# A change to a kernel

A Trainium2 kernel in raw Bass. Each change is traced through the code before it is run; then its result is given, and at the end why.

## The inputs

From the reference program:

~~~python
kernel_name = 'mk_prb_d1_jaxref_r8_616b84'
~~~

The reference program's inputs, by name, type and shape:

~~~text
L0_attn_x: float32 [4, 512, 128]
L0_attn_w_qkv: float32 [384, 128]
L0_attn_w_proj: float32 [128, 128]
L0_attn_b_proj: float32 [128]
L0_attn_rel_bias_table: float32 [32, 16]
L0_ffn_q_nw: float32 [255, 128]
L0_ffn_q_nb: float32 [255]
L0_ffn_q_w1: float32 [256, 128, 16]
L0_ffn_q_b1: float32 [256, 16]
L0_ffn_q_w2: float32 [256, 16, 128]
L0_ffn_q_b2: float32 [256, 128]
L0_ffn_k_nw: float32 [255, 128]
L0_ffn_k_nb: float32 [255]
L0_ffn_k_w1: float32 [256, 128, 16]
L0_ffn_k_b1: float32 [256, 16]
L0_ffn_k_w2: float32 [256, 16, 128]
L0_ffn_k_b2: float32 [256, 128]
L0_ffn_v_nw: float32 [255, 128]
L0_ffn_v_nb: float32 [255]
L0_ffn_v_w1: float32 [256, 128, 16]
L0_ffn_v_b1: float32 [256, 16]
L0_ffn_v_w2: float32 [256, 16, 128]
L0_ffn_v_b2: float32 [256, 128]
L0_ffn_f_nw: float32 [255, 128]
L0_ffn_f_nb: float32 [255]
L0_ffn_f_w1: float32 [256, 128, 16]
L0_ffn_f_b1: float32 [256, 16]
L0_ffn_f_w2: float32 [256, 16, 128]
L0_ffn_f_b2: float32 [256, 128]
~~~

## The kernel

This version passes the check below. Parts that the changes do not touch are left out, as marked.

~~~python
from contextlib import ExitStack
import concourse.bass as bass
from concourse import mybir
F32 = mybir.dt.float32
F32R = mybir.dt.float32r
BF16 = mybir.dt.bfloat16
I32 = mybir.dt.int32
ALU = mybir.AluOpType
ACT = mybir.ActivationFunctionType
X = mybir.AxisListType.X
P = 128
NB, NS = 4, 512
KT = NS // P
NT = NB * KT
H, D = 16, 8
HG = 4
HR = P // HG
NG = H // HG
# ... lines 19 to 21 left out
STRIP = 2 * NS - P
LEAVES, LW, NODES = 256, 16, 256
LB = P // LW
BLK = LEAVES // LB
TILES = NT + BLK
GT = 4
LOGIT_BANKS = (2, 3, 4, 5, 6, 7, 0, 1)
GROUPS = TILES // GT
GPS = GROUPS // NG
NTREE = 3
TF = 3
ROW = P + 1
WROW = 2 * P + 1
U = HG * KT
LAG = 4
SLOTS = U + LAG
WEIGH_AT = 5
STAGES = [(0, "x0"), (2, "h0"), (4, "m0"), (5, "x1"), (6, "y0"), (8, "h1"), (10, "m1"), (11, "x2"), (12, "y1"),
# ... lines 40 to 46 stand in the diff
FG = 6
F_PE = "x0 x1 h0 m0 x2 h1 m1 x3 y0 h2 m2 x4 y1 h3 m3 x5 y2 h4 m4 y3 h5 m5 y4 y5".split()
F_DVE = "x0 x1 x2 m0 x3 m1 y0 x4 m2 y1 x5 m3 y2 m4 y3 m5 y4 y5".split()
QK_AT = (1, 3, 5, 7, 9, 11, 13, 15)
ATT_TILES, ATT_FROM = (0, 5, 5, 6), (0, 2, 2, 0)
# ... lines 52 to 56 left out
def window(kt):
    return max(0, P * kt - SAT), min(NS, P * kt + P + SAT)
# ... lines 59 to 63 left out
def build(nc, x, wq, wk, wv, wp, bp, table, onehot, cf, cb, nw, nb, wl, b2, out):
    bias_hi = nc.dram_tensor("bias_hi", [H, 2 * NS], F32).ap()
    bias_lo = nc.dram_tensor("bias_lo", [H, 2 * NS], F32).ap()
    bias_bf = nc.dram_tensor("bias_bf", [H, 2 * NS], BF16).ap()
    xs = [nc.dram_tensor(f"xs{t}", [TILES * P, ROW], F32).ap() for t in range(2)]
    ys = [nc.dram_tensor(f"ys{t}", [TILES * P, P], F32).ap() for t in range(NTREE)]
    ctx = ExitStack()
    with ctx:
        def sb(name, shape, dt=F32):
            return ctx.enter_context(nc.sbuf_tensor(name, shape, dt))
        xnT = sb("xnT", [P, NB * NS])
        u_hi = sb("u_hi", [P, H, WIN], F32R)
        u_lo = sb("u_lo", [P, H, WIN], F32R)
        strip = sb("strip", [P, H, STRIP], BF16)
        qs = sb("qs", [P, 2, NS], F32R)
        km = sb("km", [P, 2, HG, NS], F32R)
        ks = sb("ks", [P, NS])
        pt = sb("pt", [P, 2, HG, NS])
        osb = sb("osb", [P, NS])
        v_all = sb("v_all", [P, NT, P])
        v_aug = sb("v_aug", [P, 2, KT, HG, HR])
        b_pT = sb("b_pT", [P, NS])
        mx = sb("mx", [P, KT, P])
        att = sb("att", [P, KT, P])
        attT = sb("attT", [P, NS])
        acc = sb("acc", [P, NT, P])
        wq_s = sb("wq_s", [P, NG, P])
        wk_s = sb("wk_s", [P, NG, P])
        wv_s = sb("wv_s", [P, P])
        wp_s = sb("wp_s", [P, P])
        rc = sb("rc", [P, KT, HG])
        far = sb("far", [P, 2, H])
        cst = sb("cst", [P, C_N])
        rev_r = sb("rev_r", [P, P], F32R)
        cbt = sb("cbt", [P, 2, P], BF16)
        xr = sb("xr", [P, NT, ROW])
        yt = sb("yt", [P, NTREE, NT, P])
        xl = sb("xl", [P, 2, GT, ROW])
        wt = sb("wt", [P, 2, GT, WROW])
        xTs = sb("xTs", [P, GT, P])
        hr = sb("hr", [P, GT, P])
        hm = sb("hm", [P, GT, P])
        yl = sb("yl", [P, GT, P])
        slot = sb("slot", [P, NTREE + 1, NT], I32)
        leaf = sb("leaf", [P, NTREE + 1, NT], I32)
# ... lines 109 to 115 stand in the diff
        end = strip[:].rearrange("p a b -> p (a b)").bitcast(F32)
        tok = lambda a: a.rearrange("p (t c) -> p t c", c=P)
        f_hi = km[0:H, 0, 0:2].rearrange("p a b -> p (a b)")
        f_lo = km[0:H, 0, 2:4].rearrange("p a b -> p (a b)")
        f_bf = attT[0:H, :].bitcast(BF16)
        bpb = att[:, 0, :]
        tab_s = osb[0:BUCKETS, 0:H]
        qT = [flat(t[:]) for t in (xTs, hr, hm, yl)]
        kT = wt[:].rearrange("p a b c -> p (a b c)")
        b_ex = [xl[:].rearrange("p a b c -> p (a b c)")[:, i * NS:(i + 1) * NS] for i in range(2)]
        f_wt = end[:, 0:FG * GT * WROW].rearrange("p (q t c) -> p q t c", q=FG, c=WROW)
        f_xl = yt[:].rearrange("p a b c -> p (a b c)")[:, 0:FG * GT * ROW].rearrange("p (q t c) -> p q t c", q=FG, c=ROW)
        f_xTs, f_hr, f_hm, f_yl = (tuple(pt[:, k // 2, k % 2 * 2 + i].rearrange("p (t c) -> p t c", c=P)
                                         for i in range(2)) for k in range(4))
        ps = ctx.enter_context(nc.psum_tensor("ps", [P, 8, NS], F32))
        OB, WB = 4, 6
        BB = {"x": 5, "h": 5, "m": 7, "y": 7}
        TB = lambda g: BB["m"] if g == NG - 1 else WB
# ... lines 134 to 140 stand in the diff
            "fx0 fx1 fx2 fx3 fx4 fx5 fw0 fw1 fw2 fw3 fw4 fw5 f_st0 f_st1 f_x f_xs f_h f_hr f_m f_hm f_y f_yl "
            "g_y g_b g_o0 g_o1 g_o2 g_o3 t_ps t_sb s_ps s_mx s_ex pT_ps pT_sb o_ps y_sb y_add dv d_out").split()}
        LX, LW_ = (S["lx0"], S["lx1"]), (S["lw0"], S["lw1"])
        FX, FW = ([S[f"{n}{q}"] for q in range(FG)] for n in ("fx", "fw"))
        FST = [S["f_st0"], S["f_st1"]]
        block = ctx.enter_context(nc.Block())
        def f_weights(eng, m, q, tiles):
            for k in tiles:
                e = eng.value_load(ew[0:1, bass.ds(m * GT + (TF * TILES + k), 1)], min_val=0, max_val=4 * BLK - 1)
                eng.dma_start(f_wt[:, q, k, :], wl[bass.ds(e, 1), :, :].rearrange("a p c -> p (a c)")).then_inc(FW[q], 16)
        @block.sync
        def _(sp):
            for n, k in CREDIT.items():
                sp.sem_inc(S[n], k)
            sp.dma_start(acc[:], x.rearrange("b (t p) c -> p (b t) c", p=P)).then_inc(S["d_x"], 16)
            sp.dma_start(cst[:], cf).then_inc(S["d_c"], 16)
            sp.dma_start(cbt[:], cb).then_inc(S["d_c"], 16)
            for i, t in enumerate((xTs, hr)):
                sp.dma_start(flat(t[0:BUCKETS]), onehot[:, i * NS:(i + 1) * NS]).then_inc(S["d_f"], 16)
            sp.dma_start(tab_s, table).then_inc(S["d_f"], 16)
            sp.dma_start(bpb, bass.AP(tensor=bp.tensor, offset=0, ap=[[0, P], [1, P]])).then_inc(S["d_w"], 16)
            for dst, src in ((wv_s, wv), (wp_s, wp), (wq_s, wq), (wk_s, wk)):
                sp.dma_start(dst[:], src).then_inc(S["d_w"], 16)
            for i, bucket in enumerate((BUCKETS // 2 - 1, BUCKETS - 1)):
                sp.dma_start(far[:, i, :], bass.AP(tensor=table.tensor, offset=bucket * H, ap=[[0, P], [1, H]])
                             ).then_inc(S["d_w"], 16)
            sp.wait_ge(S["z_mx"], 1)
            n = 3
            zeros = flat(mx[:])[:, 0:n * ROW].unsqueeze(1).to_broadcast([P, TILES // n, n * ROW])
            for t in range(2):
                sp.dma_start(xs[t].rearrange("(p a r) c -> p a (r c)", p=P, r=n),
                             zeros).then_inc(S["d_z"], 16)
            sp.wait_ge(S["tab_sb"], 3)
            sp.dma_start(bias_hi, f_hi.bitcast(F32)).then_inc(S["d_b"], 16)
            sp.dma_start(bias_lo, f_lo.bitcast(F32)).then_inc(S["d_b"], 16)
            sp.dma_start(bias_bf, f_bf).then_inc(S["d_b"], 16)
            sp.wait_ge(S["ln_out"], 4)
            sp.dma_start(t3[:, 0:3 * NODES].rearrange("p (a n) -> p a n", n=NODES), nw[:, 0:3, :]).then_inc(S["d_n"], 16)
            sp.dma_start(t3[:, 3 * NODES:6 * NODES].rearrange("p (a n) -> p a n", n=NODES),
                         bass.AP(tensor=nb.tensor, offset=0, ap=[[0, P], [NODES, 3], [1, NODES]])).then_inc(S["d_n"], 16)
            sp.wait_ge(S["d_b"], 48)
            for dst, tab in ((u_hi, bias_hi), (u_lo, bias_lo)):
                sp.dma_start(dst[:].bitcast(F32), bass.AP(tensor=tab.tensor, offset=NS - P - SAT,
                                                          ap=[[1, P], [2 * NS, H], [1, WIN]])).then_inc(S["d_u"], 16)
            sp.dma_start(strip[:], bass.AP(tensor=bias_bf.tensor, offset=0,
                                           ap=[[1, P], [2 * NS, H], [1, STRIP]])).then_inc(S["d_u"], 16)
# ... lines 187 to 189 left out
            def blocks(n):
                return [sp.value_load(ew[0:1, bass.ds(n * GT + k, 1)], min_val=0, max_val=4 * BLK - 1) for k in range(GT)]
# ... lines 192 to 203 left out
                             ).then_inc(S["st"], 16)
            def tree(t, following):
                n0 = t * GROUPS
                with sp.Fori(0, GROUPS // 2 - 1) as i:
                    for par in range(2):
# ... lines 209 to 222 stand in the diff
                weights(blocks(par), par)
            for t in range(NTREE):
                tree(t, t + 1 < NTREE)
            sp.wait_ge(S["max"], U * NB * NG + CREDIT["max"])
# ... lines 227 to 233 stand in the diff
            for q in range(FG):
                f_rows(q, q)
            def f_store(m, q):
                sp.wait_ge(S["f_yl"], m + 1 + CREDIT["f_yl"])
                sp.dma_start(ys[0][bass.ds(m * GT * P, GT * P), :].rearrange("(t p) c -> p t c", p=P), f_yl[q % 2]
# ... lines 239 to 249 left out
            for b in range(NB):
                sp.wait_ge(S[f"g_o{b}"], 16 * KT)
                sp.dma_start(out[b].rearrange("(t p) c -> p t c", p=P), acc[:, b * KT:(b + 1) * KT, :]).then_inc(S["d_out"], 16)
            sp.wait_ge(S["d_out"], 16 * NB)
        @block.gpsimd
        def _(pool):
            pool.memset(flat(mx[:]), 0.0).then_inc(S["z_mx"], 1)
            pool.memset(xr[:, :, P:ROW], 0.0).then_inc(S["ones"], 1)
            pool.memset(v_aug[:].rearrange("p a b c d -> p (a b c d)"), 1.0).then_inc(S["ones"], 1)
            def scatter(t):
# ... lines 260 to 262 left out
                for k in range(NT):
                    pool.indirect_dma_start(out=xs[t % 2][:, :], out_offset=bass.IndirectOffsetOnAxis(ap=slot[:, t, k:k + 1], axis=0),
                                            in_=xr[:, k, :], in_offset=None).then_inc(S["d_sc"], 16)
                pool.wait_ge(S["d_sc"], 16 * NT * (t + 1))
# ... lines 267 to 271 left out
                    fetch(yt[:, t, k, :], b2, leaf[:, t, k:k + 1], ALU.bypass, S["g_b"])
            def gather(t):
                pool.wait_ge(S["g_b"], 16 * NT * (t + 1))
                pool.wait_ge(S["st"], 16 * GROUPS * (t + 1) + CREDIT["st"])
# ... lines 276 to 281 stand in the diff
            pool.wait_ge(S["id"], NTREE)
            gather_b2(0)
            gather_b2(1)
            scatter(2)
# ... lines 286 to 291 stand in the diff
                fetch(acc[:, k, :], b2, leaf[:, TF, k:k + 1], ALU.add, S["g_b"])
            pool.wait_ge(S["g_b"], 16 * NT * (TF + 1))
            for q in range(2):
                pool.wait_ge(FST[q], 16 * (GROUPS // 2) + CREDIT["f_st0"])
            for k in range(NT):
                fetch(acc[:, k, :], ys[0], slot[:, TF, k:k + 1], ALU.add, S[f"g_o{k // KT}"])
        @block.vector
        def _(dve):
            V = nc.vector
            count = [0]
            def then(ins):
                count[0] += 1
                ins.then_inc(S["dv"], 1)
                dve.wait_ge(S["dv"], count[0])
            col = lambda c, n=1: cst[:, c:c + n]
            lg_bank = lambda k: bank(k).rearrange("p (t n) -> p t n", n=NODES)
            HT = NT // 2
            def norm(src, k, diff):
                for half in (slice(0, HT), slice(HT, NT)):
                    then(V.tensor_reduce(st[:, k, half], src[:, half, :], X, ALU.add))
# ... lines 312 to 318 stand in the diff
                dve.wait_ge(S["rt_out"], nth)
                then(V.reciprocal(r, st[:, 5, :]))
                then(V.tensor_tensor(e, r, r, ALU.mult))
                then(V.tensor_tensor(e, e, v, ALU.mult))
                then(V.tensor_scalar(e, e, -0.5, 1.5, ALU.mult, ALU.add))
                then(V.tensor_tensor(v, r, e, ALU.mult))
            dve.wait_ge(S["d_x"], 16)
            norm(acc[:], 0, tok(t1))
            V.tensor_scalar(st[:, 1, :], st[:, 1, :], 1.0 / P, EPS_LN, ALU.mult, ALU.add).then_inc(S["rt_in"], 1)
            inverse_root(1, 1)
            dve.sem_inc(S["ln_r"], 1)
# ... lines 330 to 335 stand in the diff
            dve.wait_ge(S["rt_out"], 2)
            then(V.tensor_scalar(st[:, 6, :], st[:, 5, :], 1e-18, None, ALU.max))
            then(V.reciprocal(st[:, 6, :], st[:, 6, :]))
            then(V.tensor_tensor(st[:, 6, :], st[:, 6, :], st[:, 3, :], ALU.mult))
            then(V.tensor_tensor(st[:, 6, :], st[:, 6, :], st[:, 5, :], ALU.add))
            V.tensor_scalar(st[:, 3, :], st[:, 6, :], 0.5, EPS_SD, ALU.mult, ALU.add).then_inc(S["rt_in"], 1)
            inverse_root(3, 3)
            dve.sem_inc(S["ln_r"], 1)
# ... lines 344 to 361 stand in the diff
                part = lambda a, n: wb[:, a * NT:(a + n) * NT].rearrange("p (t n) -> p t n", n=n)
                for nth, k in enumerate(LOGIT_BANKS):
                    dve.wait_ge(S["lg"], 8 * t + nth + 1)
                    V.tensor_tensor(bits[:, 2 * k:2 * k + 2, :], lg_bank(k), nbv.unsqueeze(1).to_broadcast([P, 2, NODES]),
# ... lines 366 to 368 left out
                for lv in range(5):
                    n = 1 << lv
                    nxt = part(at, 2 * n).rearrange("p t (j two) -> p t j two", two=2)
                    b = bits[:, :, n - 1:2 * n - 1]
                    if lv == 0:
                        V.tensor_scalar(nxt[:, :, :, 0], b, -1.0, 1.0, ALU.mult, ALU.add)
                        then(V.tensor_copy(nxt[:, :, :, 1], b))
                    else:
                        then(V.tensor_tensor(nxt[:, :, :, 1], here, b, ALU.mult))
                        then(V.tensor_tensor(nxt[:, :, :, 0], here, nxt[:, :, :, 1], ALU.subtract))
# ... lines 379 to 381 left out
                for n, nm in ((64, 2.0), (32, 4.0)):
                    kids = low.rearrange("p t (j two) -> p t j two", two=2)
                    dif, nxt = part(at, n), part(at + n, n)
                    then(V.tensor_tensor(dif, kids[:, :, :, 1], kids[:, :, :, 0], ALU.subtract))
                    then(V.scalar_tensor_tensor(dif, dif, nm, bits[:, :, n - 1:2 * n - 1], ALU.add, ALU.mult))
                    then(V.tensor_tensor(nxt, dif, kids[:, :, :, 0], ALU.add))
                    low, at = nxt, at + 2 * n
                then(V.tensor_tensor(low, low, col(C_B8, BLK).unsqueeze(1).to_broadcast([P, NT, BLK]), ALU.add))
                then(V.tensor_tensor(low, low, here, ALU.mult))
                then(V.tensor_reduce(st[:, 4, :], low, X, ALU.add))
                then(V.tensor_scalar(leaf[:, t, :], st[:, 4, :], float(LEAVES * t), None, ALU.add))
                then(V.tensor_scalar(whole[:, 0:NT], leaf[:, t, :], LB - 1, None, ALU.bitwise_and))
                dve.wait_ge(S["rk"], t + 1)
                c = lambda i, n=BLK: sm[:, i, 0:n]
                then(V.tensor_scalar(whole[:, NT:NT + BLK], ps[:, 1, 0:BLK], float(P - 1), None, ALU.add))
                then(V.tensor_scalar(whole[:, NT:NT + BLK], whole[:, NT:NT + BLK], -P, None, ALU.bitwise_and))
                then(V.tensor_copy(c(0), whole[:, NT:NT + BLK]))
                V.memset(c(2), 1.0)
                then(V.memset(c(3), 0.0))
                then(V.tensor_tensor_scan(c(3), c(2), c(0), 0.0, ALU.mult, ALU.add))
                then(V.tensor_tensor(c(1), c(3), c(0), ALU.subtract))
                rows = work[:, 32 * NT:64 * NT].rearrange("p (t n) -> p t n", n=BLK)
                V.tensor_tensor(rows, bank(0).rearrange("p (t n) -> p t n", n=BLK),
                                c(1).unsqueeze(1).to_broadcast([P, NT, BLK]), ALU.add).then_inc(S["rt"], 1)
                dve.wait_ge(S["rt"], t + 1)
                then(V.tensor_tensor(rows, rows, here, ALU.mult))
                then(V.tensor_reduce(st[:, 5, :], rows, X, ALU.add))
                V.tensor_copy(slot[:, t, :], st[:, 5, :])
# ... lines 410 to 421 stand in the diff
            nbs = t3[:, 3 * NODES:6 * NODES]
            then(V.tensor_scalar(nbs, nbs, -1.0, None, ALU.mult))
            dve.wait_ge(S["xT_sb"], 4)
            for t in range(NTREE):
                route(t, nbs[:, t * NODES:(t + 1) * NODES], bits_a, t1)
            def split_q(n, par):
                dve.wait_ge(S["h"], 2 * n + 2)
                V.scalar_tensor_tensor(qs[:, par], qs[:, par].bitcast(F32), col(C_LQ), bank(PJ[0]), ALU.mult, ALU.add
                                       ).then_inc(S["qs"], 1)
            def split_k(n, par):
                dve.wait_ge(S["h"], 2 * n + 1)
                dve.wait_ge(S["km"], HG * n + 1)
                V.scalar_tensor_tensor(ks[:], ks[:], col(C_LK), bank(PJ[1]), ALU.mult, ALU.add).then_inc(S["ks"], 1)
                dve.wait_ge(S["ks"], n + 1 + CREDIT["ks"])
                for j in range(HG):
                    V.tensor_scalar(km[:, par, j], ks[:], col(C_HEAD + j), col(C_ONE + j), ALU.mult, ALU.add
                                    ).then_inc(S["km"], 1)
            def row_max(n, g, u):
                qt, j = divmod(u, HG)
                dve.wait_ge(S["p1"], U * n + u + 1)
                dve.sem_inc(S["tick"], 1)
                b0 = P * qt
                V.tensor_tensor_reduce(out=bank(u % 2), in0=bank(u % 2), in1=strip[:, HG * g + j, b0:b0 + NS],
                                       scale=1.0, scalar=LOWEST, op0=ALU.add, op1=ALU.max,
                                       accum_out=mx[:, qt, HR * j + 24:HR * j + 25]).then_inc(S["max"], 1)
            def sub_max(n, par):
                dve.wait_ge(S["mt"], n + 1)
                V.tensor_tensor(qs[:, par], qs[:, par].bitcast(F32), bank(WB), ALU.subtract).then_inc(S["qs2"], 1)
            def normalise(n, b, g):
# ... lines 451 to 453 left out
                o = bank(TB(g)).rearrange("p (t j r) -> p t j r", t=KT, r=HR)
# ... lines 455 to 457 left out
                V.tensor_tensor(a, o[:, :, :, 0:D], rc[:].unsqueeze(3).to_broadcast([P, KT, HG, D]), ALU.mult
                                ).then_inc(S["norm"], 1)
            def add_out(b):
                dve.wait_ge(S["pr"], b + 1 + CREDIT["pr"])
                a = acc[:, bass.ds(b * KT, KT), :]
                V.tensor_tensor(a, a, bank(TB(NG - 1)).rearrange("p (t c) -> p t c", c=P), ALU.add).then_inc(S["acc"], 1)
            def stage(k, n):
                if k == "m":
# ... lines 466 to 468 left out
                    V.scalar_tensor_tensor(flat(hm[:]), bank(BB[k]), col(C_LEAF), flat(hr[:]), ALU.is_equal, ALU.mult
                                           ).then_inc(S["hm"], 1)
                elif k == "y":
                    dve.wait_ge(S["yy"], n + 1 + CREDIT["yy"])
                    dve.wait_ge(S["st"], 16 * n + CREDIT["st"])
                    V.tensor_copy(flat(yl[:]), bank(BB[k])).then_inc(S["yl"], 1)
            def attention(k, i):
                if k == "s":
                    dve.wait_ge(S["s_ps"], i + 1)
                    V.tensor_reduce(st[:, 6, i:i + 1], bank(BB["x"]), X, ALU.max, negate=True).then_inc(S["s_mx"], 1)
                else:
                    dve.wait_ge(S["o_ps"], i + 1)
                    then(V.reciprocal(st[:, 7, i:i + 1], st[:, 5, i:i + 1]))
                    V.scalar_tensor_tensor(xr[:, i, 0:P], ps[:, BB["m"], 0:P], st[:, 7, i:i + 1], xr[:, i, 0:P],
                                           ALU.mult, ALU.add).then_inc(S["y_sb"], 1)
            def step(b, g, nxt, tree):
                n = b * NG + g
# ... lines 486 to 500 left out
                if g == NG - 1:
# ... lines 502 to 505 left out
            dve.wait_ge(S["d_u"], 48)
            split_k(0, 0)
            split_q(0, 0)
            dve.wait_ge(S["d_z"], 32)
            for u in range(U):
                row_max(0, 0, u)
            sub_max(0, 0)
            with dve.Fori(0, NTREE) as b:
                for g in range(NG):
# ... lines 515 to 523 stand in the diff
            bits_f = end[:, 1024:3072].bitcast(BF16).rearrange("p (t n) -> p t n", n=NODES)
            route(TF, nbf, bits_f, end[:, 3072:5120])
            with dve.Fori(0, GROUPS // FG) as i:
                for what in F_DVE:
                    q = int(what[1])
                    m, par = i * FG + q, q % 2
                    if what[0] == "x":
                        dve.wait_ge(S["f_x"], m + 1)
                        dve.wait_ge(S["f_h"], m - 1 + CREDIT["f_h"])
                        V.tensor_copy(flat(f_xTs[par]), bank(par)).then_inc(S["f_xs"], 1)
                    elif what[0] == "m":
# ... lines 535 to 537 left out
                        V.scalar_tensor_tensor(flat(f_hm[par]), bank(4 + par), col(C_LEAF), flat(f_hr[par]), ALU.is_equal, ALU.mult
                                               ).then_inc(S["f_hm"], 1)
                    else:
                        dve.wait_ge(S["f_y"], m + 1 + CREDIT["f_y"])
                        dve.wait_ge(FST[par], i * (16 * FG // 2) + (16 * (q // 2) + CREDIT["f_st0"]))
                        V.tensor_copy(flat(f_yl[par]), bank(6 + par)).then_inc(S["f_yl"], 1)
        @block.scalar
        def _(act):
            A = nc.scalar
            def root(nth, k):
                act.wait_ge(S["rt_in"], nth)
                A.activation(st[:, 5, :], st[:, k, :], ACT.Sqrt).then_inc(S["rt_out"], 1)
            for k, (src, diff, dst) in enumerate(((acc, tok(t1), tok(t1)), (tok(t1), tok(t3), xr))):
                for i in range(NT):
                    if i % (NT // 2) == 0:
                        act.wait_ge(S["ln_m"], 2 * k + i // (NT // 2) + 1)
                    last = A.activation(tok(t2)[:, i], src[:, i], ACT.Square, bias=st[:, 2 * k, i:i + 1],
                                        accum_out=st[:, 2 * k + 1, i:i + 1])
                last.then_inc(S["ln_sq"], 1)
# ... lines 557 to 562 left out
                act.wait_ge(S["ln_sub"], k + 1)
                for i in range(NT // 2, NT):
                    last = A.activation(dst[:, i, 0:P], diff[:, i], ACT.Copy, scale=st[:, 2 * k + 1, i:i + 1])
                last.then_inc(S["ln_out"], 1)
            for k in range(4):
                act.wait_ge(S["xT_ps"], k + 1)
                A.activation(xnT[:, k * NS:(k + 1) * NS], bank(k), ACT.Copy).then_inc(S["xT_sb"], 1)
            for k in range(4):
                act.wait_ge(S["v_ps"], k + 1)
                A.activation(flat(v_all[:, 4 * k:4 * k + 4, :]), bank(k), ACT.Copy).then_inc(S["v_sb"], 1)
# ... lines 573 to 578 stand in the diff
                    act.wait_ge(S["p2"], U * n + 1)
                    A.activation(qs[:, par], bank(PJ[0]), ACT.Copy).then_inc(S["h"], 1)
                else:
                    act.wait_ge(S["km"], HG * n + 1)
                    A.activation(ks[:].bitcast(F32R), bank(PJ[1]), ACT.Copy).then_inc(S["h"], 1)
            def values(n, b, g, par):
                act.wait_ge(S["pv"], KT * n + 4)
                A.activation(v_aug[:, par, :, :, 0:D],
                             v_all[:, bass.ds(b * KT, KT), g * HG * D:(g + 1) * HG * D].rearrange("p t (j d) -> p t j d", d=D),
                             ACT.Copy).then_inc(S["vr"], 1)
            def exps(n, g, u):
                kt, j = divmod(u, HG)
                act.wait_ge(S["p2"], U * n + u + 1 + CREDIT["p2"])
                act.wait_ge(S["pv"], KT * n + kt - 1 + CREDIT["pv"])
                lo, hi = window(kt)
                cuts = [(a, b_, c) for a, b_, c in ((0, lo, far[:, 1, HG * g + j:HG * g + j + 1]), (lo, hi, 0.0),
                                                    (hi, NS, far[:, 0, HG * g + j:HG * g + j + 1])) if b_ > a]
                for a, b_, c in cuts:
                    last = A.activation(pt[:, kt % 2, j, a:b_], ps[:, 2 + u % 2, a:b_], ACT.Exp, bias=c)
                last.then_inc(S["ex"], 1)
            def stage(k, n, par):
                if k == "x":
                    act.wait_ge(S["xT"], n + 1)
                    act.wait_ge(S["hh"], n + CREDIT["hh"])
                    A.activation(flat(xTs[:]), bank(BB[k]), ACT.Copy).then_inc(S["xTs"], 1)
                elif k == "h":
                    act.wait_ge(S["hh"], n + 1 + CREDIT["hh"])
                    act.wait_ge(S["hm"], n + CREDIT["hm"])
                    for i in range(GT):
                        last = A.activation(hr[:, i, :], ps[:, BB[k], i * P:(i + 1) * P], ACT.Relu, bias=wt[:, par, i, 2 * P:WROW])
                    last.then_inc(S["hr"], 1)
            def qk_out(t):
                act.wait_ge(S["t_ps"], t + 1)
                if t == 0:
                    act.wait_ge(S["st"], 16 * NTREE * GROUPS + CREDIT["st"])
                b_ = t // 2
                A.activation(kT[:, b_ * NS:(b_ + 1) * NS] if t % 2 else qT[b_], bank(BB["xm"[t % 2]]), ACT.Copy,
                             scale=1.0 if t % 2 else float(P) ** -0.5).then_inc(S["t_sb"], 1)
            def attention(k, i):
                if k == "s":
# ... lines 619 to 621 left out
                    A.activation(b_ex[i % 2], bank(BB["x"]), ACT.Exp, bias=st[:, 6, i:i + 1], accum_out=st[:, 5, i:i + 1]
                                 ).then_inc(S["s_ex"], 1)
                else:
# ... lines 625 to 627 left out
                    A.activation(b_pT[:], bank(BB["m"]), ACT.Copy).then_inc(S["pT_sb"], 1)
            def step(b, g, nxt, tree):
                n = b * NG + g
                if nxt and g > 0:
                    high(n + 1, 1, 1 - g % 2)
                for slot_ in range(SLOTS):
                    if slot_ < U:
# ... lines 635 to 644 left out
                        qk_out(QK_AT.index(slot_))
                act.wait_ge(S["pv"], KT * n + KT + CREDIT["pv"])
                act.wait_ge(S["ot"], n + CREDIT["ot"])
                A.activation(osb[:], bank(OB), ACT.Copy).then_inc(S["osb"], 1)
                if g == NG - 1:
# ... lines 650 to 655 stand in the diff
            act.wait_ge(S["ones"], 2)
            high(0, 1, 0)
            high(0, 0, 0)
            values(0, 0, 0, 0)
            act.wait_ge(S["d_b"], 48)
            act.wait_ge(S["wsc"], 3)
            high(1, 1, 1)
            high(1, 0, 1)
            with act.Fori(0, NTREE) as b:
                for g in range(NG):
# ... lines 666 to 674 stand in the diff
                act.wait_ge(S["f_hm"], m - 1 + CREDIT["f_hm"])
                for k in range(GT):
                    last = A.activation(f_hr[q % 2][:, k, :], ps[:, 2 + q % 2, k * P:(k + 1) * P], ACT.Gelu,
                                        bias=f_wt[:, q, k, 2 * P:WROW])
                last.then_inc(S["f_hr"], 1)
# ... lines 680 to 686 stand in the diff
                for q in range(FG):
                    f_hidden(i, q)
                    if q >= 2:
                        f_next(i, q - 2)
                for q in range(FG - 2, FG):
# ... lines 692 to 695 left out
        def _(pe):
            T = nc.tensor
            ident = cst[:, C_ID:C_ID + P]
            quarter = lambda b_, k: ps[:, b_, k * P:(k + 1) * P]
            pe.wait_ge(S["d_f"], 48)
            for i, t in enumerate((xTs, hr)):
# ... lines 702 to 708 stand in the diff
                    for i in range(4):
                        last = T.transpose(quarter(b0 + k, i), src(4 * k + i), ident)
                    last.then_inc(S[done], 1)
            pe.wait_ge(S["ln_out"], 2)
            transposes(lambda i: tok(t1)[:, i, :], 0, "xT_ps")
            pe.wait_ge(S["d_w"], 16 * 7)
            pe.wait_ge(S["xT_sb"], 4)
            for k in range(4):
# ... lines 717 to 722 stand in the diff
                for k in banks:
                    for i in range(2):
                        last = T.matmul(ps[:, k, i * NODES:(i + 1) * NODES], src[:, (2 * k + i) * P:(2 * k + i + 1) * P], w,
                                        start=True, stop=True)
                    last.then_inc(S["lg"], 1)
            def ranks(t, work):
                wb = work.bitcast(BF16)
                o = wb[:, 30 * NT:62 * NT].rearrange("p (t n) -> p t n", n=BLK)
                tri, ones = cbt[:, 0], cbt[:, 1]
                pe.wait_ge(S["oh5"], t + 1)
                T.matmul(bank(0), tri, wb[:, 30 * NT:62 * NT], start=True, stop=False)
                for i in range(NT - 1):
                    T.matmul(ps[:, 0, (i + 1) * BLK:], ones, o[:, i:i + 1, :].to_broadcast([P, NT - 1 - i, BLK]),
                             start=False, stop=i == NT - 2)
                for i in range(NT):
                    last = T.matmul(ps[:, 1, 0:BLK], ones, o[:, i, :], start=i == 0, stop=i == NT - 1)
                last.then_inc(S["rk"], 1)
            pe.wait_ge(S["v_sb"], 4)
            pe.wait_ge(S["xT_sb"], 8)
            pe.wait_ge(S["d_n"], 32)
            nws = [t3[:, t * NODES:(t + 1) * NODES] for t in range(NTREE)]
            logits(xn2T, nws[0])
            for t in range(NTREE):
                if t + 1 < NTREE:
                    pe.wait_ge(S["bit"], 8 * t + 8)
                    logits(xn2T, nws[t + 1], LOGIT_BANKS[0:4])
                ranks(t, t1)
                if t + 1 < NTREE:
                    logits(xn2T, nws[t + 1], LOGIT_BANKS[4:6])
                    pe.wait_ge(S["rt"], t + 1)
                    logits(xn2T, nws[t + 1], LOGIT_BANKS[6:8])
            def project(n, b, g, which):
                T.matmul(bank(PJ[which]), (wq_s, wk_s)[which][:, g, :], xnT[:, bass.ds(b * NS, NS)], start=True, stop=True
                         ).then_inc(S["proj"], 1)
            def scores_q(n, u, par):
# ... lines 758 to 762 left out
                pe.wait_ge(S["max"], U * n + u - 1 + CREDIT["max"])
                T.matmul(bank(u % 2), qs[:, par, qt * P:(qt + 1) * P], backward(km[:, par, j, :]), start=True, stop=True
                         ).then_inc(S["p1"], 1)
            def scores_k(n, g, u, par):
# ... lines 767 to 769 left out
                pe.wait_ge(S["ex"], U * n + u - 1 + CREDIT["ex"])
                lo, hi = window(kt)
                u0 = lo - P * kt + SAT
                T.matmul(bank(2 + u % 2), km[:, par, j, kt * P:(kt + 1) * P], qs[:, par, :], start=True, stop=False)
                for half, stop in ((u_hi, False), (u_lo, True)):
                    last = T.matmul(ps[:, 2 + u % 2, lo:hi], rev_r[:], half[:, HG * g + j, u0:u0 + hi - lo], start=False, stop=stop)
                last.then_inc(S["p2"], 1)
            def weigh(n, kt, par):
                pe.wait_ge(S["ex"], U * n + HG * kt + HG + CREDIT["ex"])
# ... lines 779 to 781 left out
                for j in range(HG):
                    last = T.matmul(ps[HR * j:HR * j + HR, OB, :], v_aug[:, par, kt, j, :], pt[:, kt % 2, j, :],
                                    start=kt == 0, stop=kt == KT - 1)
                last.then_inc(S["pv"], 1)
            def max_rows(n, b, g):
                pe.wait_ge(S["max"], U * n + U + CREDIT["max"])
# ... lines 788 to 791 left out
                for k in range(KT):
                    last = T.transpose(quarter(WB, k), mx[:, k, :], ident)
                last.then_inc(S["mt"], 1)
            def tokens_first(n, g, tree):
                pe.wait_ge(S["osb"], n + 1 + CREDIT["osb"])
                if g < NG - 1:
# ... lines 798 to 800 left out
                else:
                    pe.wait_ge(S["y_sb"], NT)
# ... lines 803 to 805 left out
            def output(b):
                pe.wait_ge(S["norm"], b * NG + NG)
                for k in range(KT):
                    last = T.transpose(quarter(TB(NG - 1), k), att[:, k, :], ident)
                last.then_inc(S["at"], 1)
                pe.wait_ge(S["ats"], b + 1)
                for k in range(KT):
                    last = T.matmul(quarter(TB(NG - 1), k), attT[:, k * P:(k + 1) * P], wp_s[:], start=True, stop=True)
                last.then_inc(S["pr"], 1)
            def stage(k, n, half, par):
# ... lines 816 to 827 left out
                elif k == "m":
                    pe.wait_ge(S["yl"], n + CREDIT["yl"])
                    for i in range(GT):
                        last = T.transpose(quarter(BB[k], i), xl[:, par, i, P:ROW].to_broadcast([P, P]), ident)
# ... lines 832 to 837 left out
            def qk_in(t):
                if t == 0:
                    pe.wait_ge(S["hr"], NTREE * GROUPS + CREDIT["hr"])
                    pe.wait_ge(S["yl"], NTREE * GROUPS + CREDIT["yl"])
                    pe.wait_ge(S["g_y"], 16 * NT * 2)
                elif t == 1:
                    pe.wait_ge(S["acc"], NB - 1 + CREDIT["acc"])
# ... lines 845 to 849 left out
            def attention(k, i):
                b_, c = divmod(i, KT)
                if k == "s":
                    if i == 0:
                        pe.wait_ge(S["t_sb"], 2 * NB)
                    else:
                        pe.wait_ge(S["s_ex"], i)
                    T.matmul(bank(BB["x"]), qT[b_][:, c * P:(c + 1) * P], kT[:, b_ * NS:(b_ + 1) * NS], start=True, stop=True
                             ).then_inc(S["s_ps"], 1)
                elif k == "p":
                    pe.wait_ge(S["s_ex"], i + 1)
                    if i >= 1:
                        pe.wait_ge(S["y_sb"], i)
# ... lines 863 to 873 left out
            def step(b, g, nxt, tree):
                n = b * NG + g
# ... lines 876 to 880 left out
                for slot_ in range(SLOTS):
                    if slot_ < U:
# ... lines 883 to 891 left out
                    for k, i in stages(tree, g, slot_):
                        if k == "m" and i == 0:
                            pe.wait_ge(S["acc"], b + CREDIT["acc"])
                        stage(k, tree * GROUPS + i, tree * (GROUPS // 2) + i // 2, i % 2)
                    for k, i in reversed(attend(ATT_PE, tree, g, slot_)):
                        attention(k, i)
                    if tree is None and g == 0 and slot_ in QK_AT:
                        qk_in(QK_AT.index(slot_))
                if g == NG - 1:
# ... lines 901 to 906 stand in the diff
                    output(b)
            pe.wait_ge(S["wsc"], 3)
            pe.wait_ge(S["rt"], NTREE)
            project(0, 0, 0, 1)
            project(0, 0, 0, 0)
            for u in range(U):
# ... lines 913 to 915 left out
            project(1, 0, 1, 0)
            pe.wait_ge(S["d_u"], 48)
            with pe.Fori(0, NTREE) as b:
                for g in range(NG):
# ... lines 920 to 931 stand in the diff
                for what in F_PE:
                    q = int(what[1])
                    m, par = i * FG + q, q % 2
                    if what[0] == "x":
# ... lines 936 to 947 left out
                    elif what[0] == "m":
                        pe.wait_ge(S["f_hm"], m - 1 + CREDIT["f_hm"])
                        for k in range(GT):
                            last = T.transpose(quarter(4 + par, k), f_xl[:, q, k, P:P + 1].to_broadcast([P, P]), ident)
# ... lines 952 to 958 left out
def bucket_of(distance):
    import numpy as np
    edges = np.array([1, 2, 3, 4, 5, 6, 7, 8, 12, 16, 23, 32, 46, 64, 91])
    return (distance > 0) * (BUCKETS // 2) + np.searchsorted(edges, np.abs(distance), side="right")
def constants():
    import numpy as np
    p = np.arange(P)
    c = np.zeros((P, C_N), np.float32)
    c[:, C_ID:C_ID + P] = np.eye(P)
    c[:, C_LQ] = -((p % HR >= 2 * D) & (p % HR < 3 * D)).astype(np.float32)
    c[:, C_LK] = -((p % HR >= D) & (p % HR < 2 * D)).astype(np.float32)
    for j in range(HG):
        c[:, C_HEAD + j] = (p // HR == j) & (p % HR < 3 * D)
# ... lines 972 to 978 stand in the diff
    onehot = bucket_of(NS - 1 - d)[None, :] == np.arange(BUCKETS)[:, None]
    return c, tri, onehot.astype(np.float32)
def kernel(**inp):
    import ml_dtypes
    import numpy as np
    import concourse.bacc as bacc
    from concourse.bass_utils import run_bass_kernel_spmd
    a = {k: np.asarray(v) for k, v in inp.items()}
    c, tri, onehot = constants()
    w = a["L0_attn_w_qkv"]
    def spread(w_part, parts):
        o = np.zeros((P, NG, HG, HR), np.float32)
        v = w_part.T.reshape(P, NG, HG, D)
        for k in range(parts):
            o[:, :, :, k * D:(k + 1) * D] = v
        return o.reshape(P, NG, P)
    trees = "qkvf"
    get = lambda t, n: a[f"L0_ffn_{t}_{n}"]
    nw = np.zeros((P, 4, NODES), np.float32)
    nb = np.zeros((4, NODES), np.float32)
    wl = np.zeros((4, BLK, P, WROW), np.float32)
    b2 = np.zeros((4 * LEAVES, P), np.float32)
    for i, t in enumerate(trees):
        nw[:, i, :NODES - 1] = get(t, "nw").T
        nb[i, :NODES - 1] = get(t, "nb")
        wl[i, :, :, 0:P] = get(t, "w1").reshape(BLK, LB, P, LW).transpose(0, 2, 1, 3).reshape(BLK, P, P)
        wl[i, :, :, P:2 * P] = get(t, "w2").reshape(BLK, P, P)
        wl[i, :, :, 2 * P] = get(t, "b1").reshape(BLK, P)
        b2[i * LEAVES:(i + 1) * LEAVES] = get(t, "b2")
    arrays = {
        "x": a["L0_attn_x"], "wq": spread(w[0:P], 3), "wk": spread(w[P:2 * P], 3),
        "wv": np.ascontiguousarray(w[2 * P:].T), "wp": np.ascontiguousarray(a["L0_attn_w_proj"].T),
        "bp": a["L0_attn_b_proj"], "table": a["L0_attn_rel_bias_table"], "onehot": onehot, "cf": c,
        "cb": tri.astype(ml_dtypes.bfloat16), "nw": nw, "nb": nb, "wl": wl.reshape(4 * BLK, P, WROW), "b2": b2,
# ... lines 1013 to 1015 left out
    out = nc.dram_tensor("out", (NB, NS, P), F32, kind="ExternalOutput").ap()
    build(nc, *args, out)
    r = run_bass_kernel_spmd(nc, [{f"in_{k}": np.ascontiguousarray(v) for k, v in arrays.items()}], core_ids=[0])
    return r.results[0]["out"]
~~~

## The check

Each version is built for the chip and then run in the instruction-level simulator with its race detector on. The run must end, and the outputs must be finite and agree with the reference within bounds. A version can fail by a data race, a semaphore race, a deadlock, NaN or inf, wrong values, a read of memory that it has not written, or a refusal by the build. The simulator fills memory that was never written with NaN and refuses most reads of bytes that still belong to an earlier tile. The race detector takes semaphore waits and drains, with what follows from them, as order. Queue order serves between TensorE's matmuls and transposes, except in the row-tile case below; on another engine it does not order a compute instruction's write after an earlier compute instruction's read, whatever the distance. It also counts as data races, when nothing orders them, two engines on one PSUM bank and 32-partition quadrant, reads included; two matmuls from different row tiles of one tiling mode into one bank and quadrant; and two Pool instructions in which different Q7 cores both read or both write the same 16 partitions, the cores being counted from each operand's start partition. A wait on an engine's compute instruction covers its earlier compute instructions. Most reads of SBUF or PSUM bytes last written under another tensor's name are refused, padding included.

## Change 1, to the kernel above

~~~diff
--- before.py
+++ after.py
@@ -40,7 +40,7 @@
           (14, "h2"), (16, "m2"), (19, "y2")]
 EPS_LN, EPS_SD = 1e-5, 1e-5
 LOWEST = -3.0e38
-C_ID, C_LQ, C_LK, C_HEAD, C_ONE, C_LEAF, C_B8, C_T, C_REV, C_N = 0, 128, 129, 130, 134, 138, 139, 171, 219, 347
+C_ID, C_LQ, C_LK, C_HEAD, C_ONE, C_LEAF, C_B8, C_T, C_REV, C_N = 0, 128, 129, 130, 134, 138, 139, 171, 172, 300
 CREDIT = {"ks": 1, "km": 1, "max": 2, "acc": 1, "osb": 1, "pv": 8, "p2": 17, "ot": 1, "pr": 1, "at": 1, "ex": 2,
           "yl": 1, "hr": 1, "hh": 1, "hm": 1, "mk": 1, "yy": 1, "st": 16,
           "f_xs": 2, "f_h": 2, "f_hr": 2, "f_hm": 2, "f_y": 2, "f_yl": 2, "f_st0": 16, "f_st1": 16}
@@ -109,7 +109,8 @@
         ew = sb("ew", [P, (NTREE + 1) * TILES], I32)
         st = sb("st", [P, 8, NT])
         whole = sb("whole", [P, NT + BLK], I32)
-        sm = sb("sm", [P, 5, TILES])
+        ewc = sb("ewc", [P, NTREE + 1], I32)
+        sm = sb("sm", [P, 5, BLK])
         flat = lambda a: a.rearrange("p a b -> p (a b)")
         t1, t2, t3 = flat(pt[:, 0]), flat(pt[:, 1]), flat(yt[:, 0])
         xn2T = flat(yt[:, 1])
@@ -134,7 +135,7 @@
         PJ = (1, 0)
         bank = lambda i: ps[:, i, :]
         S = {n: ctx.enter_context(nc.semaphore(n)) for n in (
-            "d_x d_c d_w d_u d_b d_f d_z d_n d_sc z_mx "
+            "d_ew d_x d_c d_w d_u d_b d_f d_z d_n d_sc z_mx "
             "sl tick rt_in rt_out ones ln_m ln_r ln_sub ln_sq ln_out xT_ps xT_sb tab_ps tab_sb v_ps v_sb lg bit oh5 rk rt id wsc "
             "proj p1 mt p2 pv ot at pr h ex osb ats vr qs ks km max qs2 rc norm acc "
             "lx0 lx1 lw0 lw1 st xT xTs hh hr mk hm yy yl "
@@ -209,14 +210,14 @@
                         m = i * 2 + par
                         turn(t, m, par, m + n0, (t, m + 2))
                 if following:
-                    sp.wait_ge(S["id"], t + 2)
+                    sp.wait_ge(S["d_ew"], 16 * (t + 2))
                     sp.wait_ge(S["d_sc"], 16 * NT * (t + 2))
                 for par in range(2):
                     turn(t, GROUPS - 2 + par, par, n0 + GROUPS - 2 + par, (t + 1, par) if following else None)
             def f_rows(m, q):
                 sp.dma_start(f_xl[:, q], xs[TF % 2][bass.ds(m * GT * P, GT * P), :].rearrange("(t p) c -> p t c", p=P)
                              ).then_inc(FX[q], 16)
-            sp.wait_ge(S["id"], 1)
+            sp.wait_ge(S["d_ew"], 16)
             sp.wait_ge(S["d_sc"], 16 * NT)
             for par in range(2):
                 rows(0, par, par)
@@ -227,7 +228,7 @@
             sp.dma_start(end[:, 0:NODES], nw[:, TF, :]).then_inc(S["d_n"], 16)
             sp.dma_start(end[:, NODES:2 * NODES], bass.AP(tensor=nb.tensor, offset=TF * NODES, ap=[[0, P], [1, NODES]])
                          ).then_inc(S["d_n"], 16)
-            sp.wait_ge(S["id"], TF + 1)
+            sp.wait_ge(S["d_ew"], 16 * (TF + 1))
             for q in range(FG):
                 f_weights(sp, q, q, range(GT // 2))
             sp.wait_ge(S["d_sc"], 16 * NT * (TF + 1))
@@ -276,6 +277,10 @@
                 for k in range(NT):
                     fetch(yt[:, t, k, :], ys[t], slot[:, t, k:k + 1], ALU.add, S["g_y"])
                 pool.wait_ge(S["g_y"], 16 * NT * (t + 1))
+            pool.wait_ge(S["d_w"], 16 * 7)
+            pool.wait_ge(S["ln_sub"], 1)
+            pool.wait_ge(S["ln_sq"], 1)
+            nc.gpsimd.tensor_tensor(acc[:], acc[:], bpb.unsqueeze(1).to_broadcast([P, NT, P]), ALU.add).then_inc(S["wsc"], 1)
             pool.wait_ge(S["d_z"], 32)
             scatter(0)
             scatter(1)
@@ -286,6 +291,9 @@
             gather_b2(2)
             for t in range(NTREE):
                 gather(t)
+            pool.wait_ge(S["acc"], NB + CREDIT["acc"])
+            pool.wait_ge(S["y_sb"], NT)
+            nc.gpsimd.tensor_tensor(acc[:], acc[:], xr[:, :, 0:P], ALU.add).then_inc(S["y_add"], 1)
             scatter(TF)
             pool.wait_ge(S["y_add"], 1)
             for k in range(NT):
@@ -312,7 +320,18 @@
                     then(V.tensor_scalar(st[:, k, half], st[:, k, half], -1.0 / P, None, ALU.mult))
                     dve.sem_inc(S["ln_m"], 1)
                 V.tensor_tensor(diff, src, st[:, k, :].unsqueeze(2).to_broadcast([P, NT, P]), ALU.add).then_inc(S["ln_sub"], 1)
+                if k == 2:
+                    table_low()
                 dve.wait_ge(S["ln_sq"], k // 2 + 1)
+            rev = ps[0:H, WB - 1:WB + 1, :]
+            two = lambda a: a.rearrange("p (a b) -> p a b", a=2)
+            def table_high():
+                dve.wait_ge(S["tab_ps"], 1)
+                V.tensor_copy(two(f_hi), rev).then_inc(S["tab_sb"], 1)
+            def table_low():
+                dve.wait_ge(S["tab_sb"], 1)
+                V.tensor_tensor(two(f_lo), rev, two(f_hi).bitcast(F32), ALU.subtract).then_inc(S["tab_sb"], 1)
+                V.tensor_copy(two(f_bf), rev).then_inc(S["tab_sb"], 1)
             def inverse_root(k, nth):
                 v, r, e = st[:, k, :], st[:, 6, :], st[:, 7, :]
                 dve.wait_ge(S["rt_in"], nth)
@@ -330,6 +349,7 @@
             dve.wait_ge(S["ln_sub"], 1)
             V.tensor_tensor(tok(t1)[:, 0:HT], tok(t1)[:, 0:HT], st[:, 1, 0:HT].unsqueeze(2).to_broadcast([P, HT, P]), ALU.mult
                             ).then_inc(S["ln_out"], 1)
+            table_high()
             dve.wait_ge(S["ln_out"], 2)
             norm(tok(t1), 2, tok(t3))
             V.tensor_scalar(st[:, 3, :], st[:, 3, :], 1.0 / (P - 1), None, ALU.mult).then_inc(S["rt_in"], 1)
@@ -344,18 +364,10 @@
             dve.wait_ge(S["ln_sub"], 2)
             V.tensor_tensor(xr[:, 0:HT, 0:P], tok(t3)[:, 0:HT], st[:, 3, 0:HT].unsqueeze(2).to_broadcast([P, HT, P]), ALU.mult
                             ).then_inc(S["ln_out"], 1)
-            dve.wait_ge(S["tab_ps"], 1)
-            rev = ps[0:H, WB - 1:WB + 1, :]
-            two = lambda a: a.rearrange("p (a b) -> p a b", a=2)
-            V.tensor_copy(two(f_hi), rev).then_inc(S["tab_sb"], 1)
-            dve.wait_ge(S["tab_sb"], 1)
-            V.tensor_tensor(two(f_lo), rev, two(f_hi).bitcast(F32), ALU.subtract).then_inc(S["tab_sb"], 1)
-            V.tensor_copy(two(f_bf), rev).then_inc(S["tab_sb"], 1)
             dve.wait_ge(S["d_w"], 16 * 7)
             dve.wait_ge(S["d_c"], 32)
             V.tensor_copy(rev_r[:], col(C_REV, P)).then_inc(S["wsc"], 1)
             V.tensor_scalar(wq_s[:], wq_s[:], float(D) ** -0.5, None, ALU.mult).then_inc(S["wsc"], 1)
-            V.tensor_tensor(acc[:], acc[:], bpb.unsqueeze(1).to_broadcast([P, NT, P]), ALU.add).then_inc(S["wsc"], 1)
             dve.wait_ge(S["ones"], 2)
             def route(t, nbv, bits, work):
                 wb = work.bitcast(BF16)
@@ -410,12 +422,9 @@
                 if t:
                     dve.wait_ge(S["d_sc"], 16 * NT * t)
                 V.tensor_copy(xr[:, :, P], whole[:, 0:NT]).then_inc(S["sl"], 1)
-                past = wb[:, 62 * NT:62 * NT + TILES * BLK].rearrange("p (t n) -> p t n", n=BLK)
-                then(V.tensor_tensor(past, c(3).unsqueeze(1).to_broadcast([P, TILES, BLK]),
-                                     col(C_T, TILES).unsqueeze(2).to_broadcast([P, TILES, BLK]), ALU.is_le))
-                then(V.tensor_reduce(c(4, TILES), past, X, ALU.add))
-                then(V.tensor_scalar(ew[:, t * TILES:(t + 1) * TILES], c(4, TILES), float(BLK - 1), float(BLK * t),
-                                     ALU.min, ALU.add))
+                then(V.tensor_scalar(c(2), c(3), col(C_T), None, ALU.is_le))
+                then(V.tensor_reduce(sm[:, 4, 0:1], c(2), X, ALU.add))
+                then(V.tensor_scalar(ewc[:, t:t + 1], sm[:, 4, 0:1], float(BLK - 1), float(BLK * t), ALU.min, ALU.add))
                 dve.sem_inc(S["id"], 1)
             bits_a = yt[:, 2].rearrange("p a b -> p (a b)").bitcast(BF16).rearrange("p (t n) -> p t n", n=NODES)
             dve.wait_ge(S["d_n"], 32)
@@ -515,9 +524,6 @@
                     step(b, g, (b, g + 1) if g + 1 < NG else (b + 1, 0), b)
             for g in range(NG):
                 step(NB - 1, g, (NB - 1, g + 1) if g + 1 < NG else None, None)
-            dve.wait_ge(S["acc"], NB + CREDIT["acc"])
-            dve.wait_ge(S["y_sb"], NT)
-            V.tensor_tensor(acc[:], acc[:], xr[:, :, 0:P], ALU.add).then_inc(S["y_add"], 1)
             dve.wait_ge(S["d_n"], 64)
             nbf = end[:, NODES:2 * NODES]
             then(V.tensor_scalar(nbf, nbf, -1.0, None, ALU.mult))
@@ -573,6 +579,11 @@
             for k in range(4):
                 act.wait_ge(S["xT_ps"], 4 + k + 1)
                 A.activation(xn2T[:, k * NS:(k + 1) * NS], bank(4 + k), ACT.Copy).then_inc(S["xT_sb"], 1)
+            def tile_blocks(t):
+                act.wait_ge(S["id"], t + 1)
+                act.dma_start(ew[0:1, t * TILES:(t + 1) * TILES], ewc[0:TILES, t:t + 1]).then_inc(S["d_ew"], 16)
+            for t in range(NTREE):
+                tile_blocks(t)
             def high(n, which, par):
                 act.wait_ge(S["proj"], 2 * n + 2 - which)
                 if which == 0:
@@ -650,6 +661,10 @@
                     if nxt:
                         high(n + 2, 1, 1)
                         high(n + 2, 0, 1)
+                    else:
+                        for k in range(4):
+                            act.wait_ge(S["xT_ps"], 8 + k + 1)
+                            A.activation(xnT[:, k * NS:(k + 1) * NS], bank(k), ACT.Copy).then_inc(S["xT_sb"], 1)
                     act.wait_ge(S["at"], b + 1 + CREDIT["at"])
                     act.wait_ge(S["pr"], b + CREDIT["pr"])
                     A.activation(attT[:], bank(TB(g)), ACT.Copy).then_inc(S["ats"], 1)
@@ -666,9 +681,6 @@
                     step(b, g, (b, g + 1) if g + 1 < NG else (b + 1, 0), b)
             for g in range(NG):
                 step(NB - 1, g, (NB - 1, g + 1) if g + 1 < NG else None, None)
-            for k in range(4):
-                act.wait_ge(S["xT_ps"], 8 + k + 1)
-                A.activation(xnT[:, k * NS:(k + 1) * NS], bank(4 + k), ACT.Copy).then_inc(S["xT_sb"], 1)
             def f_hidden(i, q):
                 m = i * FG + q
                 act.wait_ge(S["f_h"], m + 1 + CREDIT["f_h"])
@@ -680,7 +692,8 @@
             def f_next(i, q):
                 act.wait_ge(S["f_y"], i * FG + (q + 1 + CREDIT["f_y"]))
                 f_weights(act, i * FG + (q + FG), q, range(GT // 2, GT))
-            act.wait_ge(S["id"], TF + 1)
+            tile_blocks(TF)
+            act.wait_ge(S["d_ew"], 16 * (TF + 1))
             for q in range(FG):
                 f_weights(act, q, q, range(GT // 2, GT))
             with act.Fori(0, GROUPS // FG - 1) as i:
@@ -702,7 +715,6 @@
                 b_ = WB - 1 + i
                 last = T.matmul(ps[0:H, b_, :], tab_s, flat(t[0:BUCKETS]), start=True, stop=True)
             last.then_inc(S["tab_ps"], 1)
-            pe.wait_ge(S["tab_sb"], 3)
             pe.wait_ge(S["d_c"], 32)
             def transposes(src, b0, done):
                 for k in range(4):
@@ -717,6 +729,7 @@
                 for i in range(4):
                     last = T.matmul(quarter(k, i), xnT[:, (4 * k + i) * P:(4 * k + i + 1) * P], wv_s[:], start=True, stop=True)
                 last.then_inc(S["v_ps"], 1)
+            pe.wait_ge(S["tab_sb"], 3)
             pe.wait_ge(S["ln_out"], 4)
             transposes(lambda i: xr[:, i, 0:P], 4, "xT_ps")
             def logits(src, w, banks=LOGIT_BANKS):
@@ -901,6 +914,10 @@
                     if nxt:
                         max_rows(n + 1, nxt[0], 0)
                         project(n + 2, nxt[0], 1, 1)
+                    else:
+                        pe.wait_ge(S["ex"], U * NB * NG + CREDIT["ex"])
+                        pe.wait_ge(S["y_sb"], NT)
+                        transposes(lambda i: xr[:, i, 0:P], 0, "xT_ps")
                     tokens_first(n, g, tree)
                     if nxt:
                         project(n + 2, nxt[0], 1, 0)
@@ -920,12 +937,11 @@
                     step(b, g, (b, g + 1) if g + 1 < NG else (b + 1, 0), b)
             for g in range(NG):
                 step(NB - 1, g, (NB - 1, g + 1) if g + 1 < NG else None, None)
-            pe.wait_ge(S["acc"], NB + CREDIT["acc"])
-            pe.wait_ge(S["y_sb"], NT)
-            transposes(lambda i: xr[:, i, 0:P], 4, "xT_ps")
             pe.wait_ge(S["xT_sb"], 12)
             pe.wait_ge(S["d_n"], 64)
-            logits(xnT, end[:, 0:NODES])
+            logits(xnT, end[:, 0:NODES], LOGIT_BANKS[0:5])
+            pe.wait_ge(S["acc"], NB + CREDIT["acc"])
+            logits(xnT, end[:, 0:NODES], LOGIT_BANKS[5:8])
             ranks(TF, end[:, 3072:5120])
             pe.wait_ge(S["rt"], TF + 1)
             with pe.Fori(0, GROUPS // FG) as i:
@@ -972,7 +988,7 @@
         c[:, C_ONE + j] = p == HR * j + 3 * D
     c[:, C_LEAF] = p // LW
     c[:, C_B8:C_B8 + BLK] = LB * np.arange(BLK)
-    c[:, C_T:C_T + TILES] = P * np.arange(TILES)
+    c[:, C_T] = P * p
     c[:, C_REV:C_REV + P] = np.eye(P)[::-1]
     tri = np.stack([(p[:, None] < p[None, :]).astype(np.float32), np.ones((P, P), np.float32)], axis=1)
     d = np.arange(2 * NS)
~~~

### Trace

1. The diff, hunk by hunk.
- Constants: `C_T` shrinks to one column, `C_REV` 172, `C_N` 300.
- New `ewc` [P, 4] I32; `sm` narrows from 48 to 32 columns; new semaphore `d_ew`.
- SP: three waits on `id` become waits on `d_ew`.
- Pool: takes over `acc += bpb` (increments `wsc`) and `acc += xr` (increments `y_add`).
- DVE: the table copies out of banks 5 and 6 move earlier as `table_high` and `table_low` (`tab_sb`); both `acc` adds leave, the second with its waits.
- `route`: the block index is one value per partition, written to `ewc`.
- ACT: `tile_blocks` DMAs `ewc` into row 0 of `ew`; the last `xnT` copies move into the final step and read banks 0 to 3.
- PE: the wait `tab_sb` >= 3 moves later; the last transposes move into the final step, banks 0 to 3; the last `logits` is split around the `acc` wait.
- Host: `c[:, C_T] = P * p`.

2. Constants. `C_B8` spans 139 to 170, `C_T` is 171, `C_REV` spans 172 to 299. `TILES` = 16 + 32 = 48. Partition p counts the cumulative ends in `c(3)` that are at most 128p, the old value for tile p. `c(2)` is reset by `V.memset(c(2), 1.0)` on each route. The values agree.

3. `ewc` to `ew`. The write to `ewc[:, t:t + 1]` goes through `then`, then `dve.sem_inc(S["id"], 1)`; ACT waits `id` >= t + 1. The source is 48 partitions by one element and the destination is one partition by 48, with equal counts and one dtype, so no cast is needed on ACT's queue. The Trainium skill does not say whether the builder accepts differing shapes. The `value_load` lines read only `ew[0:1, ...]`, which the four DMAs fill: 192 columns.

4. Can different increments meet a `d_ew` wait? SP's first wait is `sp.wait_ge(S["d_ew"], 16)`. ACT issues `tile_blocks(0)`, `(1)` and `(2)` with only `id` waits between them, and none waits for the previous DMA's completion. DVE raises `id` to 2 after `route(1)`. That route waits `d_sc` >= 256, and `d_sc` comes from Pool's scatter. Pool's lines 260 to 262 are left out. No printed line on DVE or Pool waits on `d_ew`. So DMA 1 can be issued while DMA 0 is in flight. The Trainium skill, "DMA: Bandwidth & Descriptors", says that with two DMAs on one semaphore a wait can pass on the later DMA's increments, and that completion is not FIFO per issuing engine. The value 16 can therefore be made of DMA 1's increments. The same holds for 32 with DMA 2. For 48, SP's wait precedes its work on tree 2, which the final route depends on, so only three DMAs exist then. For 64 all four are counted. The waits at 16 and 32 are ambiguous. The old wait on `id` counted in-order DVE increments and had no such gap.

5. The table copies. `table_high` waits `tab_ps` >= 1, which PE raises after `d_f` >= 48 alone, so no cycle forms. `table_low` waits `tab_sb` >= 1 before reading `f_hi`. PE now transposes into banks 0 to 3 and runs the v matmuls into banks 0 to 3 before `pe.wait_ge(S["tab_sb"], 3)`. That wait still precedes the transposes into banks 4 to 7. Banks 5 and 6 stay guarded.

6. Pool's first add. It writes `acc` after `ln_sub` >= 1 (DVE's last read of `acc`, covering the reduces) and `ln_sq` >= 1 (ACT's Squares). `bpb` is covered by `d_w` >= 112: one, four and two DMAs make seven. All operands are in SBUF and start at partition 0, so each Q7 core keeps its own 16 partitions. `bpb` aliases `att[:, 0, :]`; DVE's later write of `att` follows PE work behind `pe.wait_ge(S["wsc"], 3)`. Only waits for the full 3 are printed. `add_out` follows through `pr`. This access is ordered.

7. Pool's second add reads `xr[:, :, 0:P]` after `acc` >= 5 and `y_sb` >= 16. `scatter(TF)` also only reads `xr`. DVE's `route(TF)` writes column `P` only, which this add does not touch. The fetches into `acc` sit behind `pool.wait_ge(S["y_add"], 1)`. No hazard shows here.

8. The moved transposes, n = 15. Banks 2 and 3: `ex` >= 16·4·4 + 2 = 258 is the last exp. Banks 0 and 1: the last `row_max` is for n = 15, and `max_rows` waited `max` >= 258 in step 14. `y_sb` >= 16 was already required by `tokens_first` at g = 3, directly after. ACT overwrites `xnT`, whose last readers are the `project` matmuls, which come before the transposes that raise `xT_ps` to 9..12. ACT's `osb` copy precedes its new copies, so `tokens_first` still gets `osb`. There is no cycle.

9. The split `logits`. `LOGIT_BANKS[0:5]` is 2, 3, 4, 5, 6. Banks 2 and 3 are covered by `xT_sb` >= 12, and bank 4 by `osb`. Bank 5's last reader is ACT's exp, ahead of `y_sb` 16. Bank 6 was read by `normalise` for g = 2, before `norm` >= 16 in `output`. Bank 7 waits for `acc` >= 5, and banks 0 and 1 are free.

The weights in `end` are loaded by SP after `max` >= 258 and gated by `d_n` >= 64.

10. The waits removed from DVE were `acc` >= 5 and `y_sb` >= 16. `nbf` lies in `end`, guarded by `d_n` >= 64. In the route, `lg` covers PE's earlier waits, so `y_sb` >= 16 still precedes the writes to `st[:, 4]` and `st[:, 5]`. The write of `xr[:, :, P]` keeps its `d_sc` wait.

11. Weighing. The PSUM moves and the Pool adds close on printed waits. The open fault is step 4: `d_ew` is shared by three DMAs that nothing orders, and SP waits on the partial counts 16 and 32. It is met early, at SP's first `d_ew` wait before tree 0, or when DMA 1's increment lands unordered with that wait. If the semaphore is not flagged itself, the same gap would show as SP's `value_load` of `ew` racing the DMA's write. A build refusal of the 48-by-1 to 1-by-48 DMA rests on nothing printed and ranks lower. The forecast is a semaphore race on `d_ew`.

Verdict before the run: it fails with a semaphore race (chance of passing: 35 in 100).

### Result

The version failed with a semaphore race.

~~~text
SemaphoreRace: Activation (I-3755) increments semaphore 100:d_ew from 16 to 32 and is not ordered after SP (I-106)'s wait for it >= 16, which can be met by Activation (I-3753) (incremented it to 16) and also by this update: on hardware the wait may pass after either.
~~~

## Trying a fix

Step 4 found it: SP's wait for `d_ew` >= 16 (I-106) counts ACT's I-3753, yet I-3755, the second `tile_blocks` DMA, can supply the increments too. The repair here orders each DMA after its predecessor's full count; an ACT wait inside `tile_blocks` also covers the waits for 32 and 48.

~~~diff
--- before.py
+++ after.py
@@ -582,4 +582,6 @@
             def tile_blocks(t):
                 act.wait_ge(S["id"], t + 1)
+                if t:
+                    act.wait_ge(S["d_ew"], 16 * t)
                 act.dma_start(ew[0:1, t * TILES:(t + 1) * TILES], ewc[0:TILES, t:t + 1]).then_inc(S["d_ew"], 16)
             for t in range(NTREE):
~~~

With the wait, DMA t starts only after 16·t increments have landed, so its own come after those that SP's waits for 16, 32 and 48 count, and 64 is the full total. No cycle is added, since ACT waits only for DMAs it has already issued. The remaining risk is a second fault hidden by this early stop, in the moved Pool adds, the transposes into banks 0 to 3 or a left-out line; the printed waits order these, so a pass is likelier. Chance of passing: 79 in 100.

The patched version passed the check.

The run confirms that ordering each DMA after the full count of the one before cures the race; the patched version was not run on a chip. The printed waits for 16, 32, 48 and 64 are covered by that one line. ACT gives up having two of these DMAs in flight and stands at the wait before it issues the next; one semaphore per tree would be another place to mend.

## Why change 1 failed

For a wait for at least a count, an increment that the wait did not count is safe when it is ordered after the wait, or after the increments that the wait counted. Step 4 cites the Trainium skill, "DMA: Bandwidth & Descriptors", for the chip's side. Before the change the waits were on `id`, whose increments all came from DVE, in order.

A chip is exposed too: a stale entry would select wrong weights. A whole `route` lies between the two DMAs, so the window is likely narrow (not run).

The trace in hindsight. Step 4 decided it, naming the shared `d_ew` and the wait at 16 that the message reports.

The result settles step 3's doubt: the build accepted the DMA from 48 partitions into one row. The patched version adds only the wait in `tile_blocks`, so its pass bears out the orderings of steps 5 to 10 in the simulator, and the fallback race on `ew` in step 11 is absent there.

Step 4 rested partly on Pool's left-out scatter lines. Its dismissal of the wait at 48 holds on printed lines: SP loads `end` after that wait, and DVE waits `d_n` >= 64 before `route(TF)`. Step 8's "`max_rows` waited `max` >= 258 in step 14" has the right number (16·15 + 16 + 2) but the wrong step: that wait is in step 15, ahead of the moved transposes, in a call that is not printed.

To carry over. When a change replaces a compute-engine signal with DMA completions, check every wait on the new semaphore. A wait below the total of the DMAs that can already be in flight can be ambiguous, unless each later DMA is ordered after that wait or after the increments that it counts, or has its own semaphore.
